# A change to a kernel

A Trainium2 kernel in raw Bass. Each change is traced through the code before it is run; then its result is given, and at the end why.

## The inputs

The reference program's inputs, by name, type and shape:

~~~text
L0_attn_x: float32 [8, 2048, 512]
L0_attn_A: float32 [64, 64]
L0_attn_dt_A: float32 []
L0_attn_B_w: float32 [64, 512]
L0_attn_B_b: float32 [64]
L0_attn_C_w: float32 [64, 512]
L0_attn_C_b: float32 [64]
L0_attn_D_w: float32 [512, 64]
L0_attn_D_b: float32 [512]
L0_attn_conv_w: float32 [512, 1, 3]
L0_attn_conv_b: float32 [512]
L0_attn_gate_w: float32 [1024, 512]
L0_attn_gate_b: float32 [1024]
L0_attn_ln_in_g: float32 [512]
L0_attn_ln_in_b: float32 [512]
L0_attn_ln_st_g: float32 [64]
L0_attn_ln_st_b: float32 [64]
L0_ffn_W: float32 [512, 512]
L0_ffn_b: float32 [512]
L0_ffn_V_r: float32 [512, 32]
L0_ffn_C: float32 [512, 32]
~~~

## The kernel

This version passes the check below. Parts that the changes do not touch are left out, as marked.

~~~python
from contextlib import ExitStack
import numpy as np
import concourse.bass as bass
from concourse import mybir
ALU = mybir.AluOpType
ACT = mybir.ActivationFunctionType
F32 = mybir.dt.float32
I32 = mybir.dt.int32
AX_X = mybir.AxisListType.X
P = 128
B = 8
T = 2048
H = 512
S = 64
R = 32
KH = H // P
CT = 64
NC = T // CT
TOK = B * CT
NJ = TOK // P
BJ = B // NJ
EPS = 1e-5
SQUARINGS = 20
WIDE = S + 1
TERMS = 12
NQ = 4
QT = CT // NQ
PAIRS = CT // 2
CR, CE, CD, CM, CM2, SLOT = 0, 1, 2, 2 + S, 2 + 2 * S, 2 + 3 * S
OUT = [f"out{j}" for j in range(NJ)]
D_IN = [f"d_in{q}" for q in range(NQ)]
W_IN = [f"w_in{q}" for q in range(NQ)]
VEC = ["ln_g", "ln_b", "conv_w0", "conv_w1", "conv_w2", "conv_b", "gate_b", "in_gate_b", "ffn_b"]
SMALL = {"A": (0, S), "AT": (S, S), "st_g": (2 * S, 1), "st_b": (2 * S + 1, 1), "C_b": (2 * S + 2, 1),
         "dt": (2 * S + 3, 1), "pow": (2 * S + 4, SQUARINGS), "inv": (2 * S + 4 + SQUARINGS, SQUARINGS)}
SMALL_W = 2 * S + 4 + 2 * SQUARINGS
T_USERS = [("z", k, "A") for k in range(KH)] + [("wr", 0, "C")] + [("x", k, "A") for k in range(KH)] \
    + [("o", j, "C") for j in range(NJ)] + [("d", h, "A") for h in range(2)]
M_USERS = [("ffn", m, "F", "abca"[m]) for m in range(KH)] + [("conv", k, "A", "de"[k % 2]) for k in range(KH)] \
    + [("ssm", m, "C", "bceb"[m]) for m in range(KH)] + [("ig", m, "A", "decd"[m]) for m in range(KH)] \
    + [("b", 0, "A", "e")] + [("gate", m, "F", "abca"[m]) for m in range(KH)] + [("c", 0, "A", "b")]
PE_Z = (0, 0, 3, 3)
PE_FFN = (1, 2, 4, 5) + tuple(range(6, 18))
PE_W = range(9, 13)
PE_X = (18, 18, 21, 21)
PE_SSM = (19, 20, 22, 23)
PE_IG = range(24, 40)
PE_O = range(30, 46)
PE_B = range(40, 44)
PE_GATE = range(44, 60)
PE_D = (46, 50, 54, 58)
PE_C = range(60, 64)
V_CONV = (3, 4, 5, 6, 7, 8, 9, 10, 11, 12, 13, 14, 17, 18, 19, 20)
V_YS = (15, 16)
V_SG = (21, 22, 23, 24, 25, 26, 27, 28)
V_XG = (29, 30, 33, 34, 37, 38, 41, 42)
V_ADD = (35, 36, 39, 40, 43, 44, 47, 48)
V_G = (49, 50, 53, 54, 57, 58, 61, 62)
POOL_LN = range(33, 46)
PE_GATE_LAST = range(30, 46)
V_G_LAST = (37, 38, 41, 42, 49, 50, 53, 54)
PE_HALO = (0, 0, 1, 1)
PE_Z0 = (2, 2, 3, 3)
PE_WPRIME = (4, 5, 10, 11)
DVE_WPRIME = (9, 10, 12, 13)
DVE_CONV = (4, 5, 6, 7)
PE_IG0 = (8, 8, 9, 9, 10, 10, 11, 11, 12, 12, 13, 13, 14, 14, 15, 15)
PE_X0 = (10, 10, 12, 12)
DVE_XG0 = (11, 13, 15, 17)
DVE_STATS2 = (14, 15, 16, 17)
PE_B0 = (14, 16, 17, 18)
PE_C0 = (17, 18, 19, 19)
def build(nc, x, ident_d, gateT_d, WT_d, VT_d, CrT_d, BT_d, CwT_d, DT_d, vec_d, small_d, Bb_d, out):
    with ExitStack() as ctx:
        def sb(name, shape, dt=F32):
            return ctx.enter_context(nc.sbuf_tensor(name, shape, dt))
        def sem(name):
            return ctx.enter_context(nc.semaphore(name))
        ident = sb("ident", [P, P])
        gateT = sb("gateT", [P, KH, 2 * H])
        WT = sb("WT", [P, KH, H])
        BT = sb("BT", [P, KH, P])
        CwT = sb("CwT", [P, KH, P])
        DT = sb("DT", [P, H])
# ... lines 85 to 94 left out
        AC = sb("AC", [S, S])
        MT = sb("MT", [S, S])
# ... lines 97 to 100 left out
        xa = sb("xa", [P, NJ, H])
# ... lines 102 to 112 left out
        xg = sb("xg", [P, KH, TOK])
        G = [sb(f"G{p}", [P, KH, TOK]) for p in range(2)]
        cT = [sb(f"cT{p}", [S, TOK]) for p in range(2)]
# ... lines 116 to 118 left out
        wtok = sb("wtok", [P, NQ, CD + S])
        wr = sb("wr", [P, NQ, P])
        ys = sb("ys", [P, TOK])
# ... lines 122 to 128 left out
        banks = [ctx.enter_context(nc.psum_tensor(f"bank{n}", [P, TOK], F32)) for n in range(8)]
        scanP = banks[0]
        tbank = {}
        for n, (what, k, _) in enumerate(T_USERS):
            tbank[what, k] = banks[1 + n % 2]
        mbank = {(what, k): banks[{"a": 3, "b": 4, "c": 7, "d": 5, "e": 6}[bank]] for what, k, _, bank in M_USERS}
        cbank = [mbank["conv", k] for k in range(KH)]
        wbank = [banks[3 + k % 2] for k in range(KH)]
        names = """held consts bt_in gate_in weights_in halo_in xa_in xc_in dve_cleared pool_cleared pe_setup dve_setup halo_zeroed wprime_mm wprime_done bt_steps
            p_ready r_ready w_ready q_ready wT_ready rest_ready a_ready
            stats_done mv_done mean_done var_done ln_done z_done zfill y_done halo_y t1_done conv_half xnorm_done xn_done xfill xnT_done
            ig_mm igs_done xg_done b_mm dT_done dfill dtok_done c_mm cT_done
            ffn_mm silu_done gate_mm gates_done g_done
            wr_done wrfill sn_done ys_done ssm_mm sg_done ofill o_done""".split() + OUT + D_IN + W_IN
        s = {n: sem(n) for n in names}
        vcol = {n: i for i, n in enumerate(VEC)}
        def v_(name, k):
            return vec[:, vcol[name], k:k + 1]
        def sm(name):
            a, w = SMALL[name]
            return small[:, a:a + w]
        def released(user, i):
            what, k = user
            return {
                "z": lambda: ("y_done", KH, i + 2, k + 1),
                "x": lambda: ("xnT_done", KH, i + 1, k + 1),
                "wr": lambda: ("ys_done", 1, i, 0),
                "o": lambda: ("o_done", NJ, i - 1, k + 1),
                "ffn": lambda: ("silu_done", KH, i, k + 1),
                "gate": lambda: ("g_done", KH, i, k + 1),
                "ssm": lambda: ("sg_done", KH, i - 1, k + 1),
                "ig": lambda: ("xg_done", KH, i + 1, k + 1),
                "conv": lambda: ("xnorm_done", KH, i + 1, k + 1),
                "b": lambda: ("dT_done", 1, i + 1, 1),
                "d": lambda: ("dtok_done", 2, i + 1, k + 1),
                "c": lambda: ("cT_done", 1, i + 1, 1),
            }[what]()
        def parts_of(i, middle):
            if middle:
                return "AFC"
            return {-2: "z", -1: "A", 0: "AF", NC - 1: "FC", NC: "C"}.get(i, "AFC" if 0 < i < NC else "")
        def wait_for(eng, name, per, n, k):
            v = n * per + k
            if isinstance(v, int) and v <= 0:
                return
            eng.wait_ge(s[name], v)
        def wait_ln(eng, n, k):
            if n >= 0:
                wait_for(eng, "ln_done", LN_OPS, n, k - (LN_OPS - LN_Z if n > 0 else 0))
        def hold(eng):
            eng.sem_inc(s["held"], 1)
        def wait_bank(eng, users, what, k, i, middle):
            n = [u[:2] for u in users].index((what, k))
            bank_of = tbank if users is T_USERS else mbank
            back, at = 0, n
            while back < 4:
                at -= 1
                if at < 0:
                    at, back = len(users) - 1, back + 1
                same = bank_of[users[at][:2]] is bank_of[what, k]
                parts = parts_of(i if middle else i - back, middle)
                here = users[at][2] in parts or (parts == "z" and users[at][0] == "z")
                if same and here:
                    wait_for(eng, *released(users[at][:2], i - back))
                    return
        block = ctx.enter_context(nc.Block())
        @block.sync
        def _(sp):
            def load_x(dst, c, name):
                for b in range(B):
                    p0 = CT * (b % BJ)
                    sp.dma_start(dst[p0:p0 + CT, b // BJ, :], x[b, bass.ds(c * CT, CT), :]).then_inc(s[name], 16)
            for dst, src in [(small[:], small_d), (ident[:], ident_d), (vec[:], vec_d), (Bb[:], Bb_d)]:
                sp.dma_start(dst, src).then_inc(s["consts"], 16)
            for b in range(B):
                p0 = CT * (b % BJ)
                ends = x[b, :, :].rearrange("(m r) h -> m r h", r=CT)[:, 0:CT:CT - 1, :]
                sp.dma_start(xc[p0:p0 + CT, b // BJ, :], ends).then_inc(s["halo_in"], 16)
            by_rows = lambda a: a.rearrange("(k p) n -> p k n", p=P)
            sp.wait_ge(s["dve_cleared"], 1)
            sp.dma_start(BT[:, :, 0:S], by_rows(BT_d)).then_inc(s["bt_in"], 16)
            for dst, src in [(VT[:], VT_d), (CrT[:], CrT_d), (WT[:], by_rows(WT_d))]:
                sp.dma_start(dst, src).then_inc(s["weights_in"], 16)
            sp.dma_start(gateT[:], by_rows(gateT_d)).then_inc(s["gate_in"], 16)
            for dst, src in [(CwT[:, :, 0:S], by_rows(CwT_d)), (DT[0:WIDE, :], DT_d)]:
                sp.dma_start(dst, src).then_inc(s["gate_in"], 16)
            def send_d(c, q):
                if isinstance(c, int) and c == 0:
                    sp.wait_ge(s["pool_cleared"], 3)
                wait_for(sp, "dtok_done", 2, c, q // 2 + 1)
                hold(sp)
                wait_for(sp, W_IN[q], 16, c, 0)
                hold(sp)
                wait_for(sp, "w_ready", CT, c, 2 if q == NQ - 1 else QT * (q + 1) + 2 - CT)
                sp.dma_start(dw[0:B, QT * q:QT * q + QT, CD:SLOT],
                             dtok[:, q, :]).then_inc(s[D_IN[q]], 16)
            def send_w(c, q):
                wait_for(sp, "r_ready", CT, c, QT * q + QT)
                hold(sp)
                wait_for(sp, "wr_done", NQ, c, 0)
                sp.dma_start(wtok[:, q, :],
                             dw[0:B, QT * q:QT * q + QT, 0:CD + S]).then_inc(s[W_IN[q]], 16)
            def prefetch_xa(c):
                wait_for(sp, "xn_done", NJ, c, 0)
                hold(sp)
                load_x(xa, c, "xa_in")
            def reload_x(c):
                wait_for(sp, "z_done", NJ, c, NJ)
                hold(sp)
                wait_for(sp, "o_done", NJ, c, 0)
                hold(sp)
                load_x(xc, c, "xc_in")
            def send_out(c, j):
                wait_for(sp, "o_done", NJ, c, j + 1)
                hold(sp)
                for h in range(BJ):
                    sp.dma_start(out[BJ * j + h, bass.ds(c * CT, CT), :],
                                 o[CT * h:CT * h + CT, j, :]).then_inc(s[OUT[j]], 16)
            prefetch_xa(1)
            for q in range(NQ - 1):
                send_d(0, q)
            def iteration(i, parts, middle):
                if "C" in parts:
                    send_w(i - 1, NQ - 1)
                    reload_x(i - 1)
                if "F" in parts:
                    send_d(i, NQ - 1)
                if "A" in parts and (middle or i + 2 < NC):
                    prefetch_xa(i + 2)
                if "F" in parts:
                    send_w(i, 0)
                    send_w(i, 1)
                if "C" in parts:
                    for j in range(NJ):
                        send_out(i - 1, j)
                if "F" in parts:
                    send_w(i, 2)
                if "A" in parts:
                    for q in range(NQ - 1):
                        send_d(i + 1, q)
            iteration(0, "ASF", False)
            iteration(1, "ASFC", False)
            for i in range(2, NC - 2):
                iteration(i, "ASFC", True)
            iteration(NC - 2, "AFC", False)
            iteration(NC - 1, "FC", False)
            iteration(NC, "C", False)
            for name in OUT:
                sp.wait_ge(s[name], 16 * BJ * NC)
        @block.gpsimd
        def _(pool):
            nc.gpsimd.memset(minus_half[:], -0.5).then_inc(s["pool_cleared"], 1)
            nc.gpsimd.memset(dw[:, :, CD:CM], 0.0).then_inc(s["pool_cleared"], 1)
            pool.wait_ge(s["pool_cleared"], 2)
            nc.gpsimd.memset(dw[0:B, CT - 1, CR:CR + 1], -1.0)
            nc.gpsimd.memset(dw[0:B, :, CE:CE + 1], (S * EPS) ** 0.5).then_inc(s["pool_cleared"], 1)
            pool.wait_ge(s["dve_cleared"], 1)
            def step(i, t):
                wait_for(pool, "q_ready", CT, i, t + 1)
                nc.gpsimd.tensor_tensor(dw[0:B, t, CR:CR + 1], q[:], minus_half[0:B, 0:1],
                                        ALU.pow).then_inc(s["r_ready"], 1)
            def ln_op(n, k):
# ... lines 291 to 295 left out
                if k == 0:
                    if n < 3:
                        wait_for(pool, "mv_done", NJ, n, NJ)
                    else:
                        wait_for(pool, "var_done", NJ, n - 3, NJ)
                    wait_for(pool, "xn_done", NJ, n - 1, 0)
                wait_ln(pool, n, k)
                if k == 3:
# ... lines 304 to 324 left out
            for n in range(3):
                for k in range(LN_OPS if n else LN_Z):
                    ln_op(n, k)
            def iteration(i, parts):
                for t in range(CT):
                    if "F" in parts:
                        step(i, t)
                    if "S" in parts:
                        for k in range(LN_OPS):
                            if POOL_LN[k] == t:
                                ln_op(i + 3, k)
            iteration(0, "ASF")
            iteration(1, "ASFC")
            for i in range(2, NC - 2):
                iteration(i, "ASFC")
            iteration(NC - 2, "AFC")
            iteration(NC - 1, "FC")
            iteration(NC, "C")
        @block.scalar
        def _(act):
            a_ = nc.scalar.activation
            def normalise_z(n, src=xa):
                wait_ln(act, n, LN_Z)
                wait_for(act, "xfill", KH, n - 1, 0)
                for j in range(NJ):
                    a_(z[:, j, :], src[:, j, :], ACT.Identity, bias=ln[:, 6, j:j + 1],
                       scale=ln[:, 4, j:j + 1]).then_inc(s["z_done"], 1)
            def normalise_x(c, tiles):
                if tiles[0] == 0:
                    wait_ln(act, c + 1, LN_OPS)
                    wait_for(act, "zfill", KH, c + 1, KH)
                for j in tiles:
                    a_(z[:, j, :], xa[:, j, :], ACT.Identity, bias=ln[:, 5, j:j + 1],
                       scale=ln[:, 2, j:j + 1]).then_inc(s["xn_done"], 1)
            def row_means(n):
                wait_for(act, "xa_in", 16 * B, n, 0)
                wait_ln(act, n - 1, 3)
                wait_for(act, "var_done", NJ, n - 3, 0)
                for j in range(NJ):
                    wait_for(act, "mean_done", NJ, n - 3, j)
                    a_(unused[:], xa[:, j, :], ACT.Copy, scale=-1.0 / H,
                       accum_out=sums[:, 0, j:j + 1]).then_inc(s["mean_done"], 1)
            def row_vars(n):
                for j in range(NJ):
                    wait_for(act, "mean_done", NJ, n - 3, NJ)
                    wait_for(act, "var_done", NJ, n - 3, j)
                    a_(unused[:], xa[:, j, :], ACT.Square, bias=sums[:, 0, j:j + 1],
                       accum_out=sums[:, 1, j:j + 1]).then_inc(s["var_done"], 1)
            def make_y(c, k):
                wait_for(act, "zfill", KH, c + 1, k + 1)
                wait_for(act, "xnorm_done", KH, c - 1, k + 1)
                a_(y[:, k, :, 1:CT + 1], tbank["z", k][:].rearrange("p (b t) -> p b t", b=B),
                   ACT.Identity, bias=v_("ln_b", k), scale=v_("ln_g", k)).then_inc(s["y_done"], 1)
            def copy_halo(c):
                wait_for(act, "xnorm_done", KH, c, 0)
                nc.scalar.copy(y[:, :, :, 0:CT + 2:CT + 1],
                               halo[:, :, :, bass.ds(2 * c, 2, 3)]
                               ).then_inc(s["halo_y"], 1)
            def centre_tap(c, k):
                wait_for(act, "y_done", KH, c + 1, k + 1)
                if k == 0:
                    wait_for(act, "xg_done", KH, c, 0)
                elif k == 1:
                    wait_for(act, "dT_done", 1, c, 0)
                else:
                    wait_for(act, "xnorm_done", KH, c, k - 1)
                a_(cbank[k][:].rearrange("p (b t) -> p b t", b=B), y[:, k, :, 1:CT + 1],
                   ACT.Identity, bias=v_("conv_b", k), scale=v_("conv_w1", k)).then_inc(s["t1_done"], 1)
            def copy_xnT(c, k):
                wait_for(act, "xfill", KH, c, k + 1)
                wait_for(act, "ffn_mm", KH, c, 0)
                nc.scalar.copy(xnT[:, k, :], tbank["x", k][:]).then_inc(s["xnT_done"], 1)
            def input_gate(c, m):
                wait_for(act, "ig_mm", KH, c, m + 1)
                a_(mbank["ig", m][:], mbank["ig", m][:], ACT.Tanh, scale=0.5,
                   bias=v_("in_gate_b", m)).then_inc(s["igs_done"], 1)
            def copy_c(c, p):
                wait_for(act, "c_mm", 1, c, 1)
                wait_for(act, "ys_done", 1, c - 1, 0)
                a_(cT[p][:], mbank["c", 0][0:S, :], ACT.Identity, bias=sm("C_b"), scale=0.5).then_inc(s["cT_done"], 1)
            def copy_dT(c):
                wait_for(act, "b_mm", 1, c, 1)
                a_(dT[:].rearrange("p (q b t) -> p b q t", q=NQ, b=B),
                   mbank["b", 0][:].rearrange("p (b q t) -> p b q t", q=NQ, b=B),
                   ACT.Identity, bias=dbias[:]).then_inc(s["dT_done"], 1)
            def copy_dtok(c, h):
                wait_for(act, "dfill", 2, c, h + 1)
                for q in range(2 * h, 2 * h + 2):
                    wait_for(act, D_IN[q], 16, c, 0)
                nc.scalar.copy(dtok[:, 2 * h:2 * h + 2, :],
                               tbank["d", h][:, 0:6 * S].rearrange("p (q e) -> p q e", q=2)
                               ).then_inc(s["dtok_done"], 1)
            def ffn_silu(c, m, p):
                wait_for(act, "ffn_mm", KH, c, m + 1)
                if m == 0:
                    wait_for(act, "sg_done", KH, c - 1, 0)
                a_(G[p][:, m, :], mbank["ffn", m][:], ACT.Silu, bias=v_("ffn_b", m)).then_inc(s["silu_done"], 1)
            def gate_tanh(c, m):
                wait_for(act, "gate_mm", KH, c, m + 1)
                a_(mbank["gate", m][:], mbank["gate", m][:], ACT.Tanh, scale=0.5,
                   bias=v_("gate_b", m)).then_inc(s["gates_done"], 1)
            def state_normalise(c):
                wait_for(act, "wrfill", 1, c, 0)
                for q in range(NQ):
                    wait_for(act, W_IN[q], 16, c, 16)
                    a_(wr[:, q, 0:S], wtok[:, q, CD:CD + S], ACT.Copy,
                       scale=wtok[:, q, CR:CR + 1]).then_inc(s["wr_done"], 1)
            def state_affine(c):
                wait_for(act, "wrfill", 1, c, 1)
                bank = tbank["wr", 0][0:S, :]
                a_(bank, bank, ACT.Identity, bias=sm("st_b"), scale=sm("st_g")).then_inc(s["sn_done"], 1)
            for b in range(B):
                p0 = CT * (b % BJ)
                act.dma_start(xa[p0:p0 + CT, b // BJ, :], x[b, 0:CT, :]).then_inc(s["xa_in"], 16)
            act.wait_ge(s["dve_cleared"], 1)
            a_(o[0:1, 0, 0:1], ones[0:1, 0:1], ACT.Silu)
# ... lines 441 to 443 left out
            for k in range(KH):
                act.wait_ge(s["zfill"], k + 1)
                a_(halo[:, k, :, 1:2 * NC + 1], tbank["z", k][:].rearrange("p (b m) -> p b m", b=B), ACT.Identity,
                   bias=v_("ln_b", k), scale=v_("ln_g", k)).then_inc(s["y_done"], 1)
            normalise_z(1)
            def first_taps(c):
                for k in range(2):
                    make_y(c, k)
                for k in range(2):
                    centre_tap(c, k)
# ... lines 454 to 473 left out
            def iteration(i, p, parts):
                A, F, C = ("A" in parts), ("F" in parts), ("C" in parts)
                if A:
                    copy_halo(i + 1)
                    first_taps(i + 1)
                    make_y(i + 1, 2)
                if F:
                    ffn_silu(i, 0, p)
                if A:
                    make_y(i + 1, 3)
                if C:
                    state_normalise(i - 1)
                if A:
                    normalise_x(i + 1, (0, 1))
                    centre_tap(i + 1, 2)
                    normalise_x(i + 1, (2, 3))
                if F:
                    ffn_silu(i, 1, p)
                if A:
                    centre_tap(i + 1, 3)
                if C:
                    state_affine(i - 1)
                if F:
                    ffn_silu(i, 2, p)
                    ffn_silu(i, 3, p)
                if A:
                    for k in range(KH):
                        copy_xnT(i + 1, k)
                    if "S" in parts:
                        row_means(i + 3)
                    input_gate(i + 1, 0)
                    if "S" in parts:
                        row_vars(i + 3)
                    for m in range(1, KH):
                        input_gate(i + 1, m)
                    copy_dT(i + 1)
                if F:
                    gate_tanh(i, 0)
                if A:
                    copy_dtok(i + 1, 0)
                if F:
                    gate_tanh(i, 1)
                if F:
                    gate_tanh(i, 2)
                if A:
                    copy_dtok(i + 1, 1)
                if "S" in parts:
                    normalise_z(i + 3)
                if F:
                    gate_tanh(i, 3)
                if A:
                    copy_c(i + 1, 1 - p)
            iteration(0, 0, "ASF")
            iteration(1, 1, "ASFC")
            for i in range(2, NC - 2):
                iteration(i, i % 2, "ASFC")
            iteration(NC - 2, 0, "AFC")
            iteration(NC - 1, 1, "FC")
            iteration(NC, 0, "C")
        @block.vector
        def _(dve):
            done = [0]
            def link(ins):
                done[0] += 1
                ins.then_inc(s["dve_setup"], 1)
                dve.wait_ge(s["dve_setup"], done[0])
            V = nc.vector
            V.memset(ones[:], 1.0)
            V.memset(wT[:], 0.0)
            V.memset(Mscan[:], 0.0)
            V.memset(Dcat[:], 0.0)
# ... lines 545 to 551 left out
            for k in range(KH):
                V.memset(halo[:, k, :, 0:2 * NC + 2:2 * NC + 1], 0.0).then_inc(s["halo_zeroed"], 1)
            dve.wait_ge(s["consts"], 16 * 4)
            dve.wait_ge(s["dve_cleared"], 1)
            V.memset(ys[S:WIDE, :], 0.5)
            def half_stats(n, src, j, h):
                if j == 0 and h == 0:
                    wait_for(dve, "mv_done", NJ, n, 0)
                V.bn_stats(stats[:, j, h, :], src[:, j, H // 2 * h:H // 2 * (h + 1)]).then_inc(s["stats_done"], 1)
            def bn_stats(n, j, h):
                if j == 0 and h == 0:
                    wait_for(dve, "xa_in", 16 * B, n, 0)
                half_stats(n, xa, j, h)
            def aggregate(n):
                wait_for(dve, "stats_done", 2 * NJ, n, 2 * NJ)
                wait_ln(dve, n - 1, 3)
                hold(dve)
                for j in range(NJ):
                    V.bn_aggr(mv[:, j, :], stats[:, j, :, :].rearrange("p h e -> p (h e)")).then_inc(s["mv_done"], 1)
            TH, HH = TOK // 2, H // 2
            def left_tap(c, k, h):
                if h == 0:
                    wait_for(dve, "t1_done", KH, c, k + 1)
                if k == 0 and h == 0:
                    wait_for(dve, "halo_y", 1, c, 1)
                rows = slice(B // 2 * h, B // 2 * (h + 1))
                bank = cbank[k][:, TH * h:TH * (h + 1)].rearrange("p (b t) -> p b t", b=B // 2)
                V.scalar_tensor_tensor(out=bank, in0=y[:, k, rows, 0:CT], scalar=v_("conv_w0", k), in1=bank,
                                       op0=ALU.mult, op1=ALU.add).then_inc(s["conv_half"], 1)
            def right_tap(c, k, h, p):
                wait_for(dve, "conv_half", 2 * KH, c, 2 * k + h + 1)
                rows = slice(B // 2 * h, B // 2 * (h + 1))
                bank = cbank[k][:, TH * h:TH * (h + 1)].rearrange("p (b t) -> p b t", b=B // 2)
                ins = V.scalar_tensor_tensor(out=xnorm[p][:, k, TH * h:TH * (h + 1)].rearrange("p (b t) -> p b t", b=B // 2),
                                             in0=y[:, k, rows, 2:CT + 2], scalar=v_("conv_w2", k), in1=bank,
                                             op0=ALU.mult, op1=ALU.add)
                if h:
                    ins.then_inc(s["xnorm_done"], 1)
            def gated_x(c, m, h, p):
                if h == 0:
                    wait_for(dve, "igs_done", KH, c, m + 1)
                if m == 0 and h == 0:
                    wait_for(dve, "b_mm", 1, c, 0)
                    wait_for(dve, "xnorm_done", KH, c, KH)
                part = slice(TH * h, TH * (h + 1))
                ins = V.scalar_tensor_tensor(out=xg[:, m, part], in0=mbank["ig", m][:, part], scalar=1.0,
                                             in1=xnorm[p][:, m, part], op0=ALU.add, op1=ALU.mult)
                if h:
                    ins.then_inc(s["xg_done"], 1)
            def gated_silu(c, m, h, p):
                if h == 0:
                    wait_for(dve, "gates_done", KH, c, m + 1)
                    wait_for(dve, "silu_done", KH, c, m + 1)
                part = slice(TH * h, TH * (h + 1))
                ins = V.scalar_tensor_tensor(out=G[p][:, m, part], in0=mbank["gate", m][:, part], scalar=1.0,
                                             in1=G[p][:, m, part], op0=ALU.add, op1=ALU.mult)
                if h:
                    ins.then_inc(s["g_done"], 1)
            def state_times_c(c, h, p):
                if h == 0:
                    wait_for(dve, "sn_done", 1, c, 1)
                    wait_for(dve, "cT_done", 1, c, 1)
                    wait_for(dve, "ssm_mm", KH, c, 0)
                rows = slice(B // 2 * h, B // 2 * (h + 1))
                by_time = lambda a: a.rearrange("p (b q t) -> p b q t", b=B, q=NQ)[:, rows]
                ins = V.tensor_tensor(by_time(ys[0:S, :]),
                                      tbank["wr", 0][0:S, :].rearrange("p (q b t) -> p b q t", b=B, q=NQ)[:, rows],
                                      by_time(cT[p][:]), ALU.mult)
                if h:
                    ins.then_inc(s["ys_done"], 1)
            def gated_ssm(c, m, h, p):
                if h == 0:
                    wait_for(dve, "ssm_mm", KH, c, m + 1)
                if m == 0 and h == 0:
                    wait_for(dve, "g_done", KH, c, KH)
                    wait_for(dve, "ofill", NJ, c, 0)
                part = slice(TH * h, TH * (h + 1))
                ins = V.tensor_tensor(sgT[:, m, part], mbank["ssm", m][:, part], G[p][:, m, part], ALU.mult)
                if h:
                    ins.then_inc(s["sg_done"], 1)
            def add_x(c, j, h):
                if h == 0:
                    wait_for(dve, "ofill", NJ, c, j + 1)
                    wait_for(dve, OUT[j], 16 * BJ, c, 0)
                if j == 0 and h == 0:
                    wait_for(dve, "xc_in", 16 * B, c, 16 * B)
                part = slice(HH * h, HH * (h + 1))
                ins = V.tensor_tensor(o[:, j, part], tbank["o", j][:, part], xc[:, j, part], ALU.add)
                if h:
                    ins.then_inc(s["o_done"], 1)
            def square_sum(i, t):
                wait_for(dve, "w_ready", CT, i, t + 1)
                w_eps = dw[0:B, t, CE:CD + S]
                V.scalar_tensor_tensor(out=wq[:], in0=w_eps, scalar=1.0 / S, in1=w_eps, op0=ALU.mult, op1=ALU.mult,
                                       accum_out=q[:]).then_inc(s["q_ready"], 1)
            def even_step(i, t):
                before = (t - 1) % CT
                r = dw[0:B, before, CR:CR + 1]
                if i == 0 and t == 0:
                    wait_for(dve, D_IN[0], 16, i, 16)
                wait_for(dve, "r_ready", CT, i, t)
                wait_for(dve, "a_ready", PAIRS, i, t // 2)
                V.scalar_tensor_tensor(out=dw[0:B, t, CD:CM], in0=dw[0:B, before, CM:CM2], scalar=r,
                                       in1=dw[0:B, t, CD:CM], op0=ALU.mult, op1=ALU.add).then_inc(s["w_ready"], 1)
                square_sum(i, t)
                wait_for(dve, "p_ready", PAIRS, i, t // 2 + 1)
# ... lines 658 to 660 left out
            def odd_step(i, t):
# ... lines 662 to 665 left out
                V.scalar_tensor_tensor(out=dw[0:B, t, CD:CM], in0=dw[0:B, before, CM:CM2], scalar=r,
                                       in1=dw[0:B, t, CD:CM], op0=ALU.mult, op1=ALU.add).then_inc(s["w_ready"], 1)
                square_sum(i, t)
                V.transpose(wT[0:32, 0:S], dw[:, t, CD:CM]).then_inc(s["wT_ready"], 1)
                V.scalar_tensor_tensor(out=dw[0:B, t, CM:CM2], in0=dw[0:B, before, CM2:SLOT], scalar=r,
                                       in1=dw[0:B, t, CM:CM2], op0=ALU.mult, op1=ALU.add).then_inc(s["a_ready"], 1)
                if t % QT == QT - 1:
                    of, q = divmod(i * NQ + t // QT + 1, NQ)
                    if of < NC:
                        wait_for(dve, D_IN[q], 16, of, 16)
            link(V.tensor_scalar(st_b_wide[:], st_b_wide[:], sm("st_b"), None, ALU.mult))
            link(V.tensor_reduce(absrow[0:1, 7:8], Bb[:], AX_X, ALU.add))
# ... lines 678 to 700 left out
            for n in range(TERMS, 0, -1):
# ... lines 702 to 704 left out
                for first, stage, src in ((0, 0, xc), (NJ, 1, xa)):
                    piece = TERMS - n - first
                    if piece == 0:
                        dve.wait_ge(*((s["xa_in"], 16 * B) if stage else (s["halo_in"], 16 * B)))
                    if piece in range(NJ):
                        half_stats(stage, src, piece, 0)
# ... lines 711 to 715 left out
            for n in range(SQUARINGS):
# ... lines 717 to 733 left out
                if n in DVE_WPRIME:
                    k = DVE_WPRIME.index(n)
                    dve.wait_ge(s["wprime_mm"], k + 1)
                    V.tensor_tensor(WT[:, k, :], WT[:, k, :], wbank[k][:], ALU.add).then_inc(s["wprime_done"], 1)
                if n in DVE_CONV:
                    for h in range(2):
# ... lines 740 to 753 left out
            link(V.tensor_scalar(Dcat[0:S, S:2 * S], AC[:], sm("st_g"), None, ALU.mult))
# ... lines 755 to 766 left out
            def iteration(i, p, parts):
                A, F, C = ("A" in parts), ("F" in parts), ("C" in parts)
                gate_at = V_G if A else V_G_LAST
                for t in range(CT):
                    if F:
                        (odd_step if t % 2 else even_step)(i, t)
                    if A:
                        if t in V_CONV:
                            k, part = divmod(V_CONV.index(t), 4)
                            if part < 2:
                                left_tap(i + 1, k, part)
                            else:
                                right_tap(i + 1, k, part - 2, 1 - p)
                        if t in V_XG:
                            gated_x(i + 1, *divmod(V_XG.index(t), 2), 1 - p)
                    if F:
                        if t in gate_at:
                            gated_silu(i, *divmod(gate_at.index(t), 2), p)
                    if C:
                        if t in V_YS:
                            state_times_c(i - 1, V_YS.index(t), 1 - p)
                        if t in V_SG:
                            gated_ssm(i - 1, *divmod(V_SG.index(t), 2), 1 - p)
                        if t in V_ADD:
                            add_x(i - 1, *divmod(V_ADD.index(t), 2))
            iteration(0, 0, "ASF")
            iteration(1, 1, "ASFC")
            for i in range(2, NC - 2):
                iteration(i, i % 2, "ASFC")
            iteration(NC - 2, 0, "AFC")
            iteration(NC - 1, 1, "FC")
            iteration(NC, 0, "C")
        @block.tensor
        def _(pe):
            mm = nc.tensor.matmul
            tp = nc.tensor.transpose
            def fill_z(c, k, i, middle):
                wait_for(pe, "z_done", NJ, c + 1, NJ)
                wait_bank(pe, T_USERS, "z", k, i, middle)
                for j in range(NJ):
                    ins = tp(tbank["z", k][:, P * j:P * j + P], z[:, j, P * k:P * k + P], ident[:])
                ins.then_inc(s["zfill"], 1)
            def fill_x(c, k, i, middle):
                wait_for(pe, "xn_done", NJ, c, NJ)
                wait_bank(pe, T_USERS, "x", k, i, middle)
                for j in range(NJ):
                    ins = tp(tbank["x", k][:, P * j:P * j + P], z[:, j, P * k:P * k + P], ident[:])
                ins.then_inc(s["xfill"], 1)
            def fill_w(c, j, i, middle):
                if j == 0:
                    wait_for(pe, "wr_done", NQ, c, NQ)
                    wait_bank(pe, T_USERS, "wr", 0, i, middle)
                    hold(pe)
                ins = tp(tbank["wr", 0][:, P * j:P * j + P], wr[:, j, :], ident[:])
                if j == NJ - 1:
                    ins.then_inc(s["wrfill"], 1)
            def fill_o(c, j, m, i, middle):
                if m == 0:
                    wait_for(pe, "sg_done", KH, c, KH)
                    wait_bank(pe, T_USERS, "o", j, i, middle)
                ins = tp(tbank["o", j][:, P * m:P * m + P], sgT[:, m, P * j:P * j + P], ident[:])
                if m == KH - 1:
                    ins.then_inc(s["ofill"], 1)
            def fill_d(c, q, i, middle):
                if q == 0:
                    wait_for(pe, "dT_done", 1, c, 1)
                if q % 2 == 0:
                    wait_bank(pe, T_USERS, "d", q // 2, i, middle)
                    hold(pe)
                ins = mm(tbank["d", q // 2][:, 3 * S * (q % 2):3 * S * (q % 2 + 1)],
                         dT[:, P * q:P * q + P], Dcat[:],
                         start=True, stop=True)
                if q % 2:
                    ins.then_inc(s["dfill"], 1)
            def ffn(c, m, k, i, middle):
                if k == 0:
                    wait_for(pe, "xnT_done", KH, c, KH)
                    wait_bank(pe, M_USERS, "ffn", m, i, middle)
                ins = mm(mbank["ffn", m][:], WT[:, k, P * m:P * m + P], xnT[:, k, :],
                         start=(k == 0), stop=(k == KH - 1))
                if k == KH - 1:
                    ins.then_inc(s["ffn_mm"], 1)
            def gate(c, m, k, p, i, middle):
                if k == 0:
                    wait_bank(pe, M_USERS, "gate", m, i, middle)
                ins = mm(mbank["gate", m][:], gateT[:, k, P * m:P * m + P], xnorm[p][:, k, :],
                         start=(k == 0), stop=(k == KH - 1))
                if k == KH - 1:
                    ins.then_inc(s["gate_mm"], 1)
            def in_gate(c, m, k, p, i, middle):
                if k == 0:
                    wait_for(pe, "xnorm_done", KH, c, KH)
                    wait_bank(pe, M_USERS, "ig", m, i, middle)
                ins = mm(mbank["ig", m][:], gateT[:, k, H + P * m:H + P * m + P], xnorm[p][:, k, :],
                         start=(k == 0), stop=(k == KH - 1))
                if k == KH - 1:
                    ins.then_inc(s["ig_mm"], 1)
            def b_proj(c, k, i, middle):
                if k == 0:
                    wait_bank(pe, M_USERS, "b", 0, i, middle)
                wait_for(pe, "xg_done", KH, c, k + 1)
                ins = mm(mbank["b", 0][:], BT[:, k, :], xg[:, k, :], start=(k == 0), stop=(k == KH - 1))
                if k == KH - 1:
                    ins.then_inc(s["b_mm"], 1)
            def c_proj(c, k, p, i, middle):
                if k == 0:
                    wait_bank(pe, M_USERS, "c", 0, i, middle)
                ins = mm(mbank["c", 0][:], CwT[:, k, :], xnorm[p][:, k, :],
                         start=(k == 0), stop=(k == KH - 1))
                if k == KH - 1:
                    ins.then_inc(s["c_mm"], 1)
            def ssm(c, m, i, middle):
                if m == 0:
                    wait_for(pe, "ys_done", 1, c, 1)
                wait_bank(pe, M_USERS, "ssm", m, i, middle)
                mm(mbank["ssm", m][:], DT[:, P * m:P * m + P], ys[:],
                   start=True, stop=True).then_inc(s["ssm_mm"], 1)
            def look_ahead(i, u):
                wait_for(pe, "wT_ready", PAIRS, i, u + 1)
                hold(pe)
                mm(scanP[0:WIDE, 0:2 * S], wT[:, 0:WIDE], Mscan[:, 0, :], start=True, stop=False)
                mm(scanP[0:WIDE, 0:2 * S], wT[:, 32:32 + WIDE], Mscan[:, 1, :], start=False, stop=True
                   ).then_inc(s["p_ready"], 1)
            pe.wait_ge(s["consts"], 16 * 4)
            pe.wait_ge(s["dve_setup"], SETUP_VEC + 2)
            tp(scanP[0:1, 0:S], absrow[:, 0:1], ident[0:S, 0:S]).then_inc(s["pe_setup"], 1)
            pe.wait_ge(s["dve_setup"], SETUP_VEC + 3)
            mm(scanP[0:S, 0:1], ones[0:1, 0:S], absrow[0:1, 1:2], start=True, stop=True
               ).then_inc(s["pe_setup"], 1)
            for n in range(TERMS):
# ... lines 897 to 899 left out
            pe.wait_ge(s["dve_setup"], SETUP_SERIES + TERMS)
            tp(scanP[0:S, 0:S], XX[:, 0, :], ident[0:S, 0:S]).then_inc(s["pe_setup"], 1)
            for n in range(SQUARINGS):
                pe.wait_ge(s["dve_setup"], SETUP_SERIES + TERMS + 1 + n)
# ... lines 904 to 937 left out
            M = Dcat[0:S, S:2 * S]
# ... lines 939 to 941 left out
            mm(scanP[0:S, 2 * S:2 * S + B], AC[:], st_b_wide[:, 0:B], start=True, stop=True)
            mm(scanP[0:B, 3 * S:4 * S], st_b_wide[:, 0:B], AC[:], start=True, stop=True).then_inc(s["pe_setup"], 1)
            pe.wait_ge(s["dve_setup"], SETUP_M + 4)
            mm(scanP[0:S, 4 * S:5 * S], MT[:], M, start=True, stop=True).then_inc(s["pe_setup"], 1)
            pe.wait_ge(s["dve_setup"], SETUP_M + 5)
            mm(scanP[0:B, 0:2 * S], vT[:], Dcat[0:S, S:], start=True, stop=True).then_inc(s["p_ready"], 1)
            for h in range(2):
                ins = mm(scanP[0:32, 4 * S + 2 * S * h:6 * S + 2 * S * h], MT[:, 32 * h:32 * h + 32], Dcat[0:S, S:3 * S],
# ... lines 950 to 954 left out
            def iteration(i, p, parts, middle):
                A, F, C = ("A" in parts), ("F" in parts), ("C" in parts)
                gate_at = PE_GATE if A else PE_GATE_LAST
                for t in range(CT):
                    if F:
                        if t > 0 and t % 2 == 0:
                            look_ahead(i, t // 2 - 1)
                        if t == 0 and (middle or i > 0):
                            look_ahead(i - 1, PAIRS - 1)
                        if t in PE_FFN:
                            ffn(i, *divmod(PE_FFN.index(t), KH), i, middle)
                    if C:
                        if t in PE_W:
                            fill_w(i - 1, PE_W.index(t), i, middle)
                        if t in PE_SSM:
                            ssm(i - 1, PE_SSM.index(t), i, middle)
                    if A:
                        for k in range(KH):
                            if PE_Z[k] == t:
                                fill_z(i + 1, k, i, middle)
                            if PE_X[k] == t:
                                fill_x(i + 1, k, i, middle)
                    if F and t in gate_at:
                        m, k = divmod(gate_at.index(t), KH)
                        gate(i, m, k, p, i, middle)
                    if C and t in PE_O:
                        fill_o(i - 1, *divmod(PE_O.index(t), KH), i, middle)
                    if A:
                        if t in PE_IG:
                            in_gate(i + 1, *divmod(PE_IG.index(t), KH), 1 - p, i, middle)
                        if t in PE_B:
                            b_proj(i + 1, PE_B.index(t), i, middle)
                        if t in PE_D:
                            fill_d(i + 1, PE_D.index(t), i, middle)
                        if t in PE_C:
                            c_proj(i + 1, PE_C.index(t), 1 - p, i, middle)
            iteration(0, 0, "ASF", False)
            iteration(1, 1, "ASFC", False)
            for i in range(2, NC - 2):
                iteration(i, i % 2, "ASFC", True)
            iteration(NC - 2, 0, "AFC", False)
            iteration(NC - 1, 1, "FC", False)
            iteration(NC, 0, "C", False)
LN_OPS = 13
LN_Z = 8
SETUP_VEC = 7
SETUP_SERIES = SETUP_VEC + 11
SETUP_M = SETUP_SERIES + TERMS + 1 + SQUARINGS + 4
SETUP_END = SETUP_M + 6
SQ_END = 3 + TERMS + SQUARINGS
def kernel(**inputs):
    import concourse.bacc as _bacc
    from concourse.bass_utils import run_bass_kernel_spmd as _run
    a = {k: np.asarray(v) for k, v in inputs.items()}
    at = {k[len("L0_attn_"):]: v for k, v in a.items() if k.startswith("L0_attn_")}
    blocks = lambda v: v.reshape(KH, P).T
    conv = at["conv_w"].reshape(H, 3)
    parts = {"ln_g": at["ln_in_g"], "ln_b": at["ln_in_b"], "conv_w0": conv[:, 0], "conv_w1": conv[:, 1],
             "conv_w2": conv[:, 2], "conv_b": at["conv_b"], "gate_b": at["gate_b"][:H],
             "in_gate_b": at["gate_b"][H:], "ffn_b": a["L0_ffn_b"]}
# ... lines 1015 to 1020 left out
        np.broadcast_to(powers, (S, SQUARINGS)), np.broadcast_to(halves, (S, SQUARINGS))], axis=1)
# ... lines 1022 to 1028 left out
    for name, v in arrays.items():
        v = np.ascontiguousarray(v)
        held[f"in_{name}"] = v
        args.append(nc.dram_tensor(f"in_{name}", v.shape, mybir.dt.from_np(v.dtype), kind="ExternalInput").ap())
    out = nc.dram_tensor("out_0", (B, T, H), F32, kind="ExternalOutput").ap()
# ... lines 1034 to 1037 left out
~~~

## The check

Each version is built for the chip and then run in the instruction-level simulator with its race detector on. The run must end, and the outputs must be finite and agree with the reference within bounds. A version can fail by a data race, a semaphore race, a deadlock, NaN or inf, wrong values, a read of memory that it has not written, or a refusal by the build. The simulator fills memory that was never written with NaN and refuses most reads of bytes that still belong to an earlier tile.

## Change 1, to the kernel above

~~~diff
--- before.py
+++ after.py
@@ -57,8 +57,15 @@
 V_ADD = (35, 36, 39, 40, 43, 44, 47, 48)
 V_G = (49, 50, 53, 54, 57, 58, 61, 62)
 POOL_LN = range(33, 46)
-PE_GATE_LAST = range(30, 46)
-V_G_LAST = (37, 38, 41, 42, 49, 50, 53, 54)
+PE_GATE_LAST = range(25, 41)
+V_G_LAST = (30, 31, 34, 37, 38, 41, 42, 45)
+LAST = NC - 1
+PE_W_LAST = (42, 43, 53)
+PE_SSM_LAST = (48, 50, 57)
+PE_O_LAST = (52, 54, 61)
+V_YS_LAST = (46, 49, 56)
+V_SG_LAST = (50, 51, 52, 53, 59, 60)
+V_ADD_LAST = (54, 55, 57, 58, 62, 63)
 PE_HALO = (0, 0, 1, 1)
 PE_Z0 = (2, 2, 3, 3)
 PE_WPRIME = (4, 5, 10, 11)
@@ -139,7 +146,8 @@
             stats_done mv_done mean_done var_done ln_done z_done zfill y_done halo_y t1_done conv_half xnorm_done xn_done xfill xnT_done
             ig_mm igs_done xg_done b_mm dT_done dfill dtok_done c_mm cT_done
             ffn_mm silu_done gate_mm gates_done g_done
-            wr_done wrfill sn_done ys_done ssm_mm sg_done ofill o_done""".split() + OUT + D_IN + W_IN
+            wr_done wrfill sn_done ys_done ssm_mm sg_done ofill o_done
+            last_x last_wr last_wT last_sn last_ys last_ssm last_sg last_o last_add last_out""".split() + OUT + D_IN + W_IN
         s = {n: sem(n) for n in names}
         vcol = {n: i for i, n in enumerate(VEC)}
         def v_(name, k):
@@ -191,6 +199,14 @@
                 if same and here:
                     wait_for(eng, *released(users[at][:2], i - back))
                     return
+        def quarter(a, q):
+            return a.rearrange("p (b q t) -> p q b t", b=B, q=NQ)[:, q]
+        def of_rows(a):
+            return a.rearrange("p (b t) -> p b t", b=B)
+        last_p = LAST % 2
+        last_w = [banks[5 + q % 2] for q in range(NQ)]
+        last_ssm = [banks[4 + 3 * (q % 2)] for q in range(NQ)]
+        last_o = [banks[1 + q % 2] for q in range(NQ)]
         block = ctx.enter_context(nc.Block())
         @block.sync
         def _(sp):
@@ -244,6 +260,17 @@
                 for h in range(BJ):
                     sp.dma_start(out[BJ * j + h, bass.ds(c * CT, CT), :],
                                  o[CT * h:CT * h + CT, j, :]).then_inc(s[OUT[j]], 16)
+            def load_last_x():
+                wait_for(sp, "xn_done", NJ, LAST, NJ)
+                hold(sp)
+                for q in range(NQ):
+                    sp.dma_start(xa[:, q, :], x[:, CT * LAST + QT * q:CT * LAST + QT * (q + 1), :]
+                                 ).then_inc(s["last_x"], 16)
+            def send_last(q):
+                wait_for(sp, "last_add", 2, q, 2)
+                hold(sp)
+                sp.dma_start(out[:, CT * LAST + QT * q:CT * LAST + QT * (q + 1), :], z[:, q, :]
+                             ).then_inc(s["last_out"], 16)
             prefetch_xa(1)
             for q in range(NQ - 1):
                 send_d(0, q)
@@ -255,6 +282,8 @@
                     send_d(i, NQ - 1)
                 if "A" in parts and (middle or i + 2 < NC):
                     prefetch_xa(i + 2)
+                if i == LAST:
+                    load_last_x()
                 if "F" in parts:
                     send_w(i, 0)
                     send_w(i, 1)
@@ -272,9 +301,14 @@
                 iteration(i, "ASFC", True)
             iteration(NC - 2, "AFC", False)
             iteration(NC - 1, "FC", False)
-            iteration(NC, "C", False)
+            send_last(0)
+            send_last(1)
+            send_w(LAST, NQ - 1)
+            send_last(2)
+            send_last(3)
             for name in OUT:
-                sp.wait_ge(s[name], 16 * BJ * NC)
+                sp.wait_ge(s[name], 16 * BJ * LAST)
+            sp.wait_ge(s["last_out"], 16 * NQ)
         @block.gpsimd
         def _(pool):
             nc.gpsimd.memset(minus_half[:], -0.5).then_inc(s["pool_cleared"], 1)
@@ -339,7 +373,6 @@
                 iteration(i, "ASFC")
             iteration(NC - 2, "AFC")
             iteration(NC - 1, "FC")
-            iteration(NC, "C")
         @block.scalar
         def _(act):
             a_ = nc.scalar.activation
@@ -515,10 +548,10 @@
                     gate_tanh(i, 1)
                 if F:
                     gate_tanh(i, 2)
+                if "S" in parts:
+                    normalise_z(i + 3)
                 if A:
                     copy_dtok(i + 1, 1)
-                if "S" in parts:
-                    normalise_z(i + 3)
                 if F:
                     gate_tanh(i, 3)
                 if A:
@@ -529,7 +562,15 @@
                 iteration(i, i % 2, "ASFC")
             iteration(NC - 2, 0, "AFC")
             iteration(NC - 1, 1, "FC")
-            iteration(NC, 0, "C")
+            for q in range(NQ):
+                if q == 0:
+                    wait_for(act, "wrfill", 1, LAST, 0)
+                wait_for(act, W_IN[q], 16, LAST, 16)
+                a_(wr[:, q, 0:S], wtok[:, q, CD:CD + S], ACT.Copy,
+                   scale=wtok[:, q, CR:CR + 1]).then_inc(s["last_wr"], 1)
+                wait_for(act, "last_wT", 1, q, 1)
+                bank = last_w[q][0:S, 0:P]
+                a_(bank, bank, ACT.Identity, bias=sm("st_b"), scale=sm("st_g")).then_inc(s["last_sn"], 1)
         @block.vector
         def _(dve):
             done = [0]
@@ -639,6 +680,32 @@
                 ins = V.tensor_tensor(o[:, j, part], tbank["o", j][:, part], xc[:, j, part], ALU.add)
                 if h:
                     ins.then_inc(s["o_done"], 1)
+            def last_states(q):
+                wait_for(dve, "last_sn", 1, q, 1)
+                if q == 0:
+                    wait_for(dve, "cT_done", 1, LAST, 1)
+                    wait_for(dve, "ssm_mm", KH, LAST, 0)
+                V.tensor_tensor(of_rows(ys[0:S, P * q:P * (q + 1)]), of_rows(last_w[q][0:S, 0:P]),
+                                quarter(cT[last_p][:], q), ALU.mult).then_inc(s["last_ys"], 1)
+            def last_gated(q, h):
+                if h == 0:
+                    wait_for(dve, "last_ssm", 1, q, 1)
+                    if q == 0:
+                        wait_for(dve, "g_done", KH, LAST, KH)
+                        wait_for(dve, "b_mm", 1, LAST, 1)
+                for m in range(2 * h, 2 * h + 2):
+                    ins = V.tensor_tensor(of_rows(xg[:, m, P * q:P * (q + 1)]),
+                                          of_rows(last_ssm[q][:, P * m:P * (m + 1)]),
+                                          quarter(G[last_p][:, m, :], q), ALU.mult)
+                ins.then_inc(s["last_sg"], 1)
+            def last_sum(q, h):
+                if h == 0:
+                    wait_for(dve, "last_o", 1, q, 1)
+                    if q == 0:
+                        dve.wait_ge(s["last_x"], 16 * NQ)
+                        wait_for(dve, "xfill", KH, LAST, KH)
+                part = slice(HH * h, HH * (h + 1))
+                V.tensor_tensor(z[:, q, part], last_o[q][:, part], xa[:, q, part], ALU.add).then_inc(s["last_add"], 1)
             def square_sum(i, t):
                 wait_for(dve, "w_ready", CT, i, t + 1)
                 w_eps = dw[0:B, t, CE:CD + S]
@@ -789,13 +856,24 @@
                             gated_ssm(i - 1, *divmod(V_SG.index(t), 2), 1 - p)
                         if t in V_ADD:
                             add_x(i - 1, *divmod(V_ADD.index(t), 2))
+                    if i == LAST:
+                        if t in V_YS_LAST:
+                            last_states(V_YS_LAST.index(t))
+                        if t in V_SG_LAST:
+                            last_gated(*divmod(V_SG_LAST.index(t), 2))
+                        if t in V_ADD_LAST:
+                            last_sum(*divmod(V_ADD_LAST.index(t), 2))
             iteration(0, 0, "ASF")
             iteration(1, 1, "ASFC")
             for i in range(2, NC - 2):
                 iteration(i, i % 2, "ASFC")
             iteration(NC - 2, 0, "AFC")
             iteration(NC - 1, 1, "FC")
-            iteration(NC, 0, "C")
+            last_states(3)
+            for h in range(2):
+                last_gated(3, h)
+            for h in range(2):
+                last_sum(3, h)
         @block.tensor
         def _(pe):
             mm = nc.tensor.matmul
@@ -881,6 +959,34 @@
                 wait_bank(pe, M_USERS, "ssm", m, i, middle)
                 mm(mbank["ssm", m][:], DT[:, P * m:P * m + P], ys[:],
                    start=True, stop=True).then_inc(s["ssm_mm"], 1)
+            def last_fill_w(q):
+                wait_for(pe, "last_wr", 1, q, 1)
+                if q == 0:
+                    wait_for(pe, "xg_done", KH, LAST, KH)
+                    wait_for(pe, "sg_done", KH, LAST, 0)
+                if q >= 2:
+                    wait_for(pe, "last_ys", 1, q - 2, 1)
+                tp(last_w[q][:, 0:P], wr[:, q, :], ident[:]).then_inc(s["last_wT"], 1)
+            def last_mm(q):
+                wait_for(pe, "last_ys", 1, q, 1)
+                if q < 2:
+                    wait_for(pe, "sg_done", KH, LAST, 0)
+                    wait_for(pe, "g_done", KH, LAST, KH)
+                else:
+                    wait_for(pe, "last_sg", 2, q - 2, 2)
+                for m in range(KH):
+                    ins = mm(last_ssm[q][:, P * m:P * (m + 1)], DT[:, P * m:P * (m + 1)], ys[:, P * q:P * (q + 1)],
+                             start=True, stop=True)
+                ins.then_inc(s["last_ssm"], 1)
+            def last_fill_o(q):
+                wait_for(pe, "last_sg", 2, q, 2)
+                if q < 2:
+                    wait_for(pe, "o_done", NJ, LAST, 0)
+                else:
+                    wait_for(pe, "last_add", 2, q - 2, 2)
+                for m in range(KH):
+                    ins = tp(last_o[q][:, P * m:P * (m + 1)], xg[:, m, P * q:P * (q + 1)], ident[:])
+                ins.then_inc(s["last_o"], 1)
             def look_ahead(i, u):
                 wait_for(pe, "wT_ready", PAIRS, i, u + 1)
                 hold(pe)
@@ -977,6 +1083,13 @@
                     if F and t in gate_at:
                         m, k = divmod(gate_at.index(t), KH)
                         gate(i, m, k, p, i, middle)
+                    if i == LAST:
+                        if t in PE_W_LAST:
+                            last_fill_w(PE_W_LAST.index(t))
+                        if t in PE_SSM_LAST:
+                            last_mm(PE_SSM_LAST.index(t))
+                        if t in PE_O_LAST:
+                            last_fill_o(PE_O_LAST.index(t))
                     if C and t in PE_O:
                         fill_o(i - 1, *divmod(PE_O.index(t), KH), i, middle)
                     if A:
@@ -994,7 +1107,9 @@
                 iteration(i, i % 2, "ASFC", True)
             iteration(NC - 2, 0, "AFC", False)
             iteration(NC - 1, 1, "FC", False)
-            iteration(NC, 0, "C", False)
+            last_fill_w(3)
+            last_mm(3)
+            last_fill_o(3)
 LN_OPS = 13
 LN_Z = 8
 SETUP_VEC = 7
~~~

### Trace

1. Hunks in order.
 - Constants: `PE_GATE_LAST` moves to 25..40, `V_G_LAST` to 30..45; `LAST` = 31 and six last-chunk schedules are added.
 - Ten semaphores `last_*`.
 - Helpers `quarter`, `of_rows`; `last_w` = banks 5,6,5,6; `last_ssm` = 4,7,4,7; `last_o` = 1,2,1,2.
 - SP: `load_last_x` into `xa`, `send_last` from `z`; `iteration(NC)` is replaced; final waits change.
 - Pool: `iteration(NC)`, which did nothing, goes.
 - ACT: `normalise_z(i + 3)` goes before `copy_dtok(i + 1, 1)`; a quarter loop over `wr` and `last_w` replaces `iteration(NC)`.
 - DVE: `last_states` (`ys`), `last_gated` (`xg`), `last_sum` (`z`).
 - PE: `last_fill_w`, `last_mm`, `last_fill_o`.

2. Earlier gates in iteration 31 ("FC", p=1). Gate banks are 3,4,7,3. `wait_bank` for gate 0 finds ffn 3: `silu_done` 128. Gate 1 (t=29) finds ssm 3: `sg_done` 124, given by DVE at t=28. DVE t=28 needs only the look-ahead that PE issues at t=28, so no cycle. Gate 2 finds ssm 1. Gate 3 (t=37) finds gate 0: `g_done` 125, DVE t=31. Gate matmuls end at t=28, 32, 36, 40; DVE takes them at 30, 34, 38, 42. Each is later in the pairing of PE and DVE, and `gated_silu` still waits `gates_done` and `silu_done`. `G[1]` is disjoint from the `G[0]` that `gated_ssm(30)` reads.

3. Could moving `normalise_z` make a cycle or expose `z`? It waits `ln_done` through op 8, issued by Pool at t=40, and `xfill` 4(i+2), meaning the transposes of chunk i+1 have read `z`. The preceding `gate_tanh(i, 2)` already needs PE t=55, so Pool t=40 adds no later dependency. The delayed `dtok_done` is awaited explicitly by `send_d` and by bank release `"d"`. The first DVE wait on a D_IN of the next chunk, at t=63, is for D_IN[0], which hangs on `copy_dtok(i + 1, 0)`, still earlier. Parts of `ln_op`, `even_step` and `odd_step` are left out; the verdict does not use them.

4. SP order in iteration 31: `send_w(30,3)`, `reload_x(30)`, `send_d(31,3)`, `load_last_x`, `send_w(31,0)`, `send_w(31,1)`, four `send_out(30,j)`, `send_w(31,2)`. `load_last_x` waits `xn_done` 128, the last `normalise_x` reader of `xa`; row means and variances for n=32 precede it on ACT, and `prefetch_xa` ends at c=31. Four DMAs share `last_x`, but DVE waits the full 64, so partial counts (the Trainium skill, "DMA: Bandwidth & Descriptors", warns of them) cannot pass the wait. Source [8,16,512] against 128 rows gives row b·16+t, the same flattening as `wtok[:, q, :]` takes from `dw[0:B, ...]`. `OUT` waits 16·2·31 equal the 31 chunks sent; `last_out` 64 equals four sends.

5. ACT loop. `wr` is rewritten after `wrfill` 31, that is after chunk 30's transposes. `wtok` arrives by W_IN[q] = 512; `send_w(31,q)` itself waits `wr_done` 124, chunk 30's reads. For q=0, `last_wr` 1, then wait `last_wT` 1, then the in-place affine on bank 5 rows 0:64. For q=3 W_IN[3] comes from `send_w(LAST, 3)`, after `send_last(1)`.

6. `last_fill_w`. Are banks 5 and 6 free at t=42, 43? Bank 5 served conv and ig 0, 3 of chunk 31: `xg_done` 128 covers the DVE reads. Bank 6 served ig 1 (same), ssm 2 of chunk 30 (`sg_done` 124) and b of chunk 31, read by `copy_dT(31)` on ACT. That last is not in `last_fill_w`, yet PE's `fill_d(31,0)` already passed `dT_done` 32 in iteration 30. For q=2 and 3 `last_ys` 1 and 2 release the bank after DVE's read. Closed.

7. `last_states`: `last_sn` q+1, `cT_done` 32 and `ssm_mm` 124 (chunk 30's `ys` reads). `copy_c(31, 1)` wrote `cT[1]`, and `last_p` = 1. Bank columns are (b t); `quarter(cT, q)` picks (b t) out of (b q t); `ys` columns 128q on get the same order. One PSUM input, legal. Row 64 stays the 0.5 that the setup wrote.

8. `last_mm`: banks 4 and 7. Their earlier users are ssm 0, 1, 3 of chunk 30 (`sg_done` 124) and gates 1, 2 of 31 (`g_done` 128); c of chunk 31 in bank 4 was released through ffn 1's `cT_done` 32. Could four `start=True` matmuls in one bank spoil each other? The Trainium skill, "PSUM — Partial Sum Buffer", says the start clears bits and not data, and each matmul here is a whole group in its own 128 columns; nothing accumulates. q=2 waits `last_sg` 2, q=3 waits `last_sg` 4: the bank's prior reads.

9. `last_gated` writes `xg`. Its last readers are chunk 31's `b_proj`; `b_mm` 32 comes from the last of them. Quarters use disjoint columns. `last_sg` is incremented once per h on the second of two VectorE operations, so 2q+2 means all four m; VectorE is strict FIFO per the Trainium skill, "TensorE: Matmul & The Clock Gate". `quarter(G[1][:, m, :], q)` matches the `last_ssm` columns.

10. `last_fill_o` and `last_sum`. Banks 1 and 2 are last read by `add_x(30, j)`: `o_done` 124, DVE t=48, awaited at PE t=52. q=2 waits `last_add` 2, q=3 waits 4. Output rows are (b t) tokens, columns 128m features, matching `xa[:, q, :]`. Does writing `z` race? `xfill` 128 says chunk 31's transposes have read it, and those followed `normalise_x(31)`. `normalise_z` ends at n=32, earlier on ACT. `send_last` waits `last_add` 2q+2, both halves.

11. Deadlock walk, in order of t:
 - PE 42, 43: `last_wr` 1, 2 need gate 3's matmul (PE 40), then W_IN[0], W_IN[1] (`r_ready` 16 and 32).
 - DVE 46: `last_sn` 1. PE 48: `last_ys` 1. DVE 49: `last_sn` 2, from before ACT's W_IN[2] wait. PE 50: `last_ys` 2.
 - DVE 50, 51 use PE 48; DVE 52, 53 use PE 50. PE 52 needs `last_sg` 2 (DVE 51); PE 54 needs 4 (DVE 53).
 - PE 53: `last_wr` 3 needs W_IN[2], behind `send_out(30,3)`, DVE 48.
 - DVE 54, 55 use PE 52; DVE 56 uses PE 53; DVE 57, 58 use PE 54; PE 57 uses DVE 56; DVE 59, 60 use PE 57; PE 61 uses DVE 60; DVE 62, 63 use PE 61.
 - Look-aheads are issued at the start of each even t, before the added waits, so the scan is never blocked by them in a ring.
 - Tail q=3: W_IN[3] after `send_last(1)` (DVE 58) and Pool's step 63; then fill, affine, `last_states(3)`, `last_mm(3)`, `last_gated(3)`, `last_fill_o(3)`, `last_sum(3)`, `send_last(3)`.
 Every edge points backward.

12. Names and sizes: `LAST` is an int and the loops are Python ranges, so `i == LAST` is decided at build. Semaphores total 82, below the 256 on the core, of which some are reserved. No new buffers. The removed `iteration(NC)` held chunk 31's normalise, gating, add and send, all replaced; its `xc` reload is replaced by `xa`.

13. Weighing: no access was found without an order, the counts meet and the layouts agree. The riskiest new access is the bank 6 write in `last_fill_w(1)` over `copy_dT(31)`'s read, closed by `wait_for(pe, "dT_done", 1, c, 1)` in `fill_d`. The remaining doubt is the DMA shapes and left-out lines. The forecast is a pass.

Verdict before the run: it passes the check (chance of passing: 88 in 100).

### Result

The version passed the check. It also gave the right result on a Trainium2 chip.

## Why change 1 passed

A near version failed with a data race:

~~~text
PsumBankConflict: PSUM bank conflict (core 0): DVE READ(bank5) and the earlier Activation WRITE(bank5) both use PSUM bank 5, partitions 0-31, and nothing orders them: the earlier instruction is Activation instruction #1600 and engine DVE is only synchronized with Activation instructions through #1599.
Prior Instruction I-11877 : ACT Activation wait:S[last_wT]>=2 out=[dt.float32@bank5_set+128:[[512, 64], [1, 128]]] in=[dt.float32@bank5_set+128:[[512, 64], [1, 128]], dt.float32@small_set+129:[[172, 64], [1, 1]], dt.float32@small_set+128:[[172, 64], [1, 1]], 0] func=ActivationFunctionType.Identity  update:S[last_sn]++1
[cut]
~~~

From that version to this one:

~~~diff
--- before.py
+++ after.py
@@ -204,6 +204,7 @@
         def of_rows(a):
             return a.rearrange("p (b t) -> p b t", b=B)
-        last_w, last_p = banks[5], LAST % 2
-        last_ssm = [banks[6 + q % 2] for q in range(NQ)]
+        last_p = LAST % 2
+        last_w = [banks[5 + q % 2] for q in range(NQ)]
+        last_ssm = [banks[4 + 3 * (q % 2)] for q in range(NQ)]
         last_o = [banks[1 + q % 2] for q in range(NQ)]
         block = ctx.enter_context(nc.Block())
@@ -569,5 +570,5 @@
                    scale=wtok[:, q, CR:CR + 1]).then_inc(s["last_wr"], 1)
                 wait_for(act, "last_wT", 1, q, 1)
-                bank = last_w[0:S, P * q:P * (q + 1)]
+                bank = last_w[q][0:S, 0:P]
                 a_(bank, bank, ACT.Identity, bias=sm("st_b"), scale=sm("st_g")).then_inc(s["last_sn"], 1)
         @block.vector
@@ -685,5 +686,5 @@
                     wait_for(dve, "cT_done", 1, LAST, 1)
                     wait_for(dve, "ssm_mm", KH, LAST, 0)
-                V.tensor_tensor(of_rows(ys[0:S, P * q:P * (q + 1)]), of_rows(last_w[0:S, P * q:P * (q + 1)]),
+                V.tensor_tensor(of_rows(ys[0:S, P * q:P * (q + 1)]), of_rows(last_w[q][0:S, 0:P]),
                                 quarter(cT[last_p][:], q), ALU.mult).then_inc(s["last_ys"], 1)
             def last_gated(q, h):
@@ -963,5 +964,8 @@
                 if q == 0:
                     wait_for(pe, "xg_done", KH, LAST, KH)
-                tp(last_w[:, P * q:P * (q + 1)], wr[:, q, :], ident[:]).then_inc(s["last_wT"], 1)
+                    wait_for(pe, "sg_done", KH, LAST, 0)
+                if q >= 2:
+                    wait_for(pe, "last_ys", 1, q - 2, 1)
+                tp(last_w[q][:, 0:P], wr[:, q, :], ident[:]).then_inc(s["last_wT"], 1)
             def last_mm(q):
                 wait_for(pe, "last_ys", 1, q, 1)
~~~

The easiest place to break was the PSUM bank of the transposed state. In the near version all four quarters lay in `banks[5]`, as column slices `P * q:P * (q + 1)`. The message names the ACT affine that waits `last_wT` >= 2 (quarter 1, output at bank5+128) against a DVE read of bank 5. That read is likely `last_states(0)`: on `last_sn` it waits only for 1, given by quarter 0's affine, and its other waits, `cT_done` 32 and `ssm_mm` 124, are for earlier work, so nothing orders it with quarter 1's affine. Disjoint columns do not help. The rule comes from the message and from the Trainium skill, "PSUM — Partial Sum Buffer": two engines on one bank and 32-partition quadrant collide whatever the addresses.

Here `last_w = [banks[5 + q % 2] for q in range(NQ)]` puts neighbouring quarters in banks 5 and 6. A bank returns two quarters later, and `wait_for(pe, "last_ys", 1, q - 2, 1)` holds the transpose until DVE has read it; the affine waits for that transpose through `last_wT`, so it too comes after the read.

Bank 6 brings an older user, ssm 2 of chunk 30, covered by the added `sg_done` wait. `last_ssm` moves from banks 6 and 7 to banks 4 and 7, so it does not meet `last_w` in bank 6.

The trace in hindsight. The forecast was right. Step 6 decided it: banks 5 and 6 alternate, and "`last_ys` 1 and 2 release the bank after DVE's read". It tested the PE writes and did not set quarter 1's affine against quarter 0's DVE read, the pair behind the near version's message; step 13 ranked the `copy_dT` read of bank 6 above it.

Step 6's list of bank 6's users leaves out conv 1 and 3 of chunk 31; ig 1 came after them. Two further details are false. Step 8's "Their earlier users are ssm 0, 1, 3 of chunk 30" with gates 1, 2 and c leaves out ffn 1 in bank 4 and ffn 2 and ig 2 in bank 7; the gates came after them. Step 11's "`r_ready` 16 and 32" are the waits 31·64+16 = 2000 and 2016.

The result settles step 13's doubt about DMA shapes and left-out lines.

To carry over. When a tail is cut into quarters that PE, ACT and DVE handle in turn, check that quarter q+1's write lies in another PSUM bank or 32-partition quadrant than quarter q's pending read, or that a wait orders the two; separate columns of one bank and quadrant do not suffice.
